# A change to a kernel

A Trainium2 kernel in Tile for eight cores. Each change is traced through the code before it is run; then its result is given, and at the end why.

## The inputs

From the reference program:

~~~python
kernel_name = 'mk_seq_preln_d1_jaxref_r8_d7b363'
_drawn_inputs = setup_float32
def setup_float32(seed: int=0):
    np.random.seed(seed)
    _w = jnp.asarray
    def _L0_attn_setup():
        import jax, jax.numpy as jnp
        import numpy as np
        NUM_HEADS = 16
        DIM = 128
        key = jax.random.key(0)
        kx, kwq, kbq, kwk, kbk = jax.random.split(key, 5)
        B, N, C = (2, 256, DIM)
        s = 1.0 / np.sqrt(C)
        return {'x': jax.random.normal(kx, (B, N, C), dtype=jnp.float32), 'Wq': jax.random.normal(kwq, (C, C), dtype=jnp.float32) * s, 'bq': jax.random.normal(kbq, (C,), dtype=jnp.float32) * 0.01, 'Wk': jax.random.normal(kwk, (C, C), dtype=jnp.float32) * s, 'bk': jax.random.normal(kbk, (C,), dtype=jnp.float32) * 0.01}
    _L0_attn_in = _L0_attn_setup()
    def _L0_ffn_setup():
        import jax, jax.numpy as jnp
        import numpy as np
        D_MODEL = 128
        N_EXPERTS = 8
        TOP_K = 2
        FFN_HIDDEN = 4 * D_MODEL
        key = jax.random.key(0)
        ks = jax.random.split(key, 6)
        def xavier(k, shape):
            fan_in, fan_out = (shape[-2], shape[-1])
            lim = jnp.sqrt(6.0 / (fan_in + fan_out))
            return jax.random.uniform(k, shape, jnp.float32, -lim, lim)
        x = jax.random.normal(ks[0], (4, 256, D_MODEL), jnp.float32)
        w_gate = xavier(ks[1], (N_EXPERTS, D_MODEL))
        W1 = xavier(ks[2], (N_EXPERTS, D_MODEL, FFN_HIDDEN))
        b1 = jnp.zeros((N_EXPERTS, FFN_HIDDEN), jnp.float32)
        W2 = xavier(ks[3], (N_EXPERTS, FFN_HIDDEN, D_MODEL))
        b2 = jnp.zeros((N_EXPERTS, D_MODEL), jnp.float32)
        return {'x': x, 'w_gate': w_gate, 'W1': W1, 'b1': b1, 'W2': W2, 'b2': b2}
    _L0_ffn_in = _L0_ffn_setup()
    _d = {'L0_attn_x': _L0_attn_in['x'], 'L0_attn_Wq': _L0_attn_in['Wq'], 'L0_attn_bq': _L0_attn_in['bq'], 'L0_attn_Wk': _L0_attn_in['Wk'], 'L0_attn_bk': _L0_attn_in['bk'], 'L0_ffn_w_gate': _L0_ffn_in['w_gate'], 'L0_ffn_W1': _L0_ffn_in['W1'], 'L0_ffn_b1': _L0_ffn_in['b1'], 'L0_ffn_W2': _L0_ffn_in['W2'], 'L0_ffn_b2': _L0_ffn_in['b2']}
    _x0 = _d['L0_attn_x']
    _d['L0_attn_x'] = jax.random.normal(jax.random.fold_in(jax.random.key(0), 1), (4, 512, 128), dtype=_x0.dtype)
    del _x0
    return _d
def setup_float32(seed=0):
    import zlib
    import numpy as np
    out = dict(_drawn_inputs(seed))
    spreads = {'L0_ffn_b1': (0.0, 0.1), 'L0_ffn_b2': (0.0, 0.1)}
    factors = {'L0_attn_bq': 37.686, 'L0_attn_bk': 3.684}
    for name, (base, spread) in spreads.items():
        noise = np.random.default_rng([zlib.crc32(name.encode()), seed]).standard_normal(out[name].shape)
        drawn = base * np.exp(spread * noise) if base else spread * noise
        out[name] = jnp.asarray(drawn.astype(out[name].dtype))
    for name, factor in factors.items():
        out[name] = (out[name] * factor).astype(out[name].dtype)
    return out
def setup_inputs():
    return {k: jnp.asarray(v).astype(jnp.bfloat16) for k, v in setup_float32(0).items()}
~~~

## The kernel

This version passes the check below.

~~~python
import numpy as np
import ml_dtypes
from concourse import mybir, bass
AF = mybir.ActivationFunctionType
ALU = mybir.AluOpType
AX = mybir.AxisListType
BF = mybir.dt.bfloat16
F32 = mybir.dt.float32
I32 = mybir.dt.int32
SCALE = 128.0 ** -0.5
EPS = 1e-5
def input_shard_spec():
    return {"L0_attn_x": (("core_a", "core_b"), None, None)}
def kernel(tc, ins, outs):
    nc = tc.nc
    out = outs[0]
    with (
        tc.sbuf_pool(name="cst", bufs=1) as cst,
        tc.sbuf_pool(name="wk", bufs=2) as wk,
        tc.psum_pool(name="ps_s", bufs=2) as ps_s,
        tc.psum_pool(name="ps_a", bufs=2) as ps_a,
        tc.psum_pool(name="ps_m", bufs=2) as ps_m,
    ):
        x_sb = cst.tile([128, 2, 2, 128], BF, name="x_sb")
        nc.sync.dma_start(out=x_sb[:], in_=ins["L0_attn_x"][0].rearrange("(h p t) d -> p h t d", h=2, t=2))
        half = nc.vector.partition_id() % 2
        c128 = np.zeros((128, 132), np.float32)
        c128[:, :128] = np.eye(128)
        for j in range(4):
            c128[:, 128 + j] = ((np.arange(128) % 32) // 8 == j)
        c_dr = nc.inline_tensor(c128.astype(ml_dtypes.bfloat16), name="c_ident")
        cb = cst.tile([128, 132], BF, name="cb")
        nc.scalar.dma_start(out=cb[:], in_=c_dr[:, :])
        ident = cb[:, 0:128]
        wkq = cst.tile([128, 2, 128], BF, name="wkq")
        nc.sync.dma_start(out=wkq[:, 0, :], in_=ins["L0_attn_Wk"][:, :])
        nc.scalar.dma_start(out=wkq[:, 1, :], in_=ins["L0_attn_Wq"][:, :])
        brow = cst.tile([1, 2, 128], BF, name="brow")
        nc.gpsimd.dma_start(out=brow[:, 0, :], in_=ins["L0_attn_bk"][:].unsqueeze(0))
        nc.gpsimd.dma_start(out=brow[:, 1, :], in_=ins["L0_attn_bq"][:].unsqueeze(0))
        wg = cst.tile([8, 128], BF, name="wg")
        nc.gpsimd.dma_start(out=wg[:], in_=ins["L0_ffn_w_gate"][:, :])
        w1 = cst.tile([128, 8, 512], BF, name="w1")
        nc.sync.dma_start(out=w1[:], in_=ins["L0_ffn_W1"].rearrange("e d h -> d e h"))
        w2 = cst.tile([128, 8, 4, 128], BF, name="w2")
        nc.sync.dma_start(out=w2[:], in_=ins["L0_ffn_W2"].rearrange("e (p c) d -> p e c d", c=4))
        b1t = cst.tile([128, 2, 512], BF, name="b1t")
        nc.gpsimd.dma_start(out=b1t[0:128:32, :, :], in_=ins["L0_ffn_b1"].rearrange("(s g) h -> g s h", g=4))
        b2r = cst.tile([1, 1024], BF, name="b2r")
        nc.gpsimd.dma_start(out=b2r[:], in_=ins["L0_ffn_b2"][:, :].flatten().unsqueeze(0))
        nc.scalar.preload_act_table_set("natural_log_exp_and_others")
        ones = cst.tile([128, 128], BF, name="ones")
        nc.vector.memset(ones[:], 1.0)
        epst = cst.tile([128, 1], F32, name="epst")
        nc.vector.memset(epst[:], EPS)
        tri = cst.tile([128, 8, 8], F32, name="tri")
        nc.gpsimd.memset(tri[:], 0.0)
        for e in range(1, 8):
            nc.gpsimd.memset(tri[:, e, 0:e], 1.0)
        en = cst.tile([128, 8], F32, name="en")
        nc.gpsimd.memset(en[:], float(np.exp(1.0)))
        mhalf = cst.tile([128, 1], F32, name="mhalf")
        nc.gpsimd.memset(mhalf[:], -0.5)
        mskf = cst.tile([128, 4], F32, name="mskf")
        nc.vector.tensor_copy(mskf[:], cb[:, 128:132])
        kT = cst.tile([128, 4, 128], BF, name="kT")
        vaug = cst.tile([128, 4, 16, 10], BF, name="vaug")
        nc.gpsimd.memset(vaug[:, :, :, 8:10], 1.0)
        qm = cst.tile([128, 2, 4, 128], BF, name="qm")
        xown = cst.tile([128, 2, 128], BF, name="xown")
        wgT = cst.tile([128, 8], BF, name="wgT")
        pt = ps_m.tile([128, 8], BF, name="m")
        nc.tensor.transpose(pt[:], wg[:], ident[0:8, 0:8])
        nc.vector.tensor_copy(wgT[:], pt[:])
        def ln1_tile(i):
            hsel = half if i < 2 else 1 - half
            t = i % 2
            xs = x_sb[:, bass.ds(hsel, 1), t, :].squeeze(1)
            st = wk.tile([128, 6], F32, name="st")
            mv = wk.tile([128, 2], F32, name="mv")
            nc.vector.bn_stats(st[:], xs)
            nc.vector.bn_aggr(mv[:], st[:])
            lg = wk.tile([128, 1], F32, name="lg")
            nc.scalar.activation(lg[:], mv[:, 1:2], AF.Ln, bias=epst[:])
            rs = wk.tile([128, 1], F32, name="rs")
            nc.scalar.activation(rs[:], lg[:], AF.Exp, scale=-0.5)
            xn = wk.tile([128, 128], BF, name="xn")
            nc.vector.tensor_scalar(xn[:], xs, mv[:, 0:1], rs[:], op0=ALU.subtract, op1=ALU.mult)
            p = ps_m.tile([128, 128], BF, name="m")
            nc.tensor.transpose(p[:], xn[:], ident)
            xnT = wk.tile([128, 128], BF, name="xnT")
            nc.vector.tensor_copy(xnT[:], p[:])
            pq = ps_m.tile([128, 3, 128], F32, name="m")
            nc.tensor.matmul(pq[:, 0, :], lhsT=brow[:, 0, :], rhs=ones[0:1, :], start=True, stop=False, skip_group_check=True)
            nc.tensor.matmul(pq[:, 0, :], lhsT=wkq[:, 0, :], rhs=xnT[:], start=False, stop=True, skip_group_check=True)
            if i < 2:
                nc.tensor.matmul(pq[:, 1, :], lhsT=brow[:, 1, :], rhs=ones[0:1, :], start=False, stop=False, skip_group_check=True)
                nc.tensor.matmul(pq[:, 1, :], lhsT=wkq[:, 1, :], rhs=xnT[:], start=False, stop=True, skip_group_check=True)
            nc.tensor.matmul(pq[:, 2, :], lhsT=ones[0:1, :], rhs=brow[:, 0, :], start=False, stop=False, skip_group_check=True)
            nc.tensor.matmul(pq[:, 2, :], lhsT=xnT[:], rhs=wkq[:, 0, :], start=False, stop=True, skip_group_check=True)
            nc.vector.tensor_copy(kT[:, i, :], pq[:, 0, :])
            if i < 2:
                for j in range(4):
                    nc.vector.tensor_scalar(qm[:, t, j, :], pq[:, 1, :], mskf[:, j:j + 1], None, op0=ALU.mult)
            nc.vector.tensor_copy(vaug[:, i, :, 0:8], pq[:, 2, :].rearrange("p (h d) -> p h d", d=8))
            if i < 2:
                nc.vector.tensor_copy(xown[:, t, :], xs)
        for i in range(4):
            ln1_tile(i)
        def attention(t):
            av = ps_a.tile([128, 16, 10], F32, name="acc")
            first = True
            for kc in range(4):
                for gp in range(2):
                    s = ps_s.tile([128, 2, 4, 128], F32, name="s")
                    for g2 in range(2):
                        g = 2 * gp + g2
                        nc.tensor.matmul(
                            s[:, g2, :, :], lhsT=kT[32 * g:32 * g + 32, kc, :], rhs=qm[32 * g:32 * g + 32, t, :, :],
                            start=True, stop=True, skip_group_check=True)
                    p = wk.tile([128, 8, 128], BF, name="p")
                    nc.scalar.activation(p[:], s[:].rearrange("p a b c -> p (a b) c"), AF.Exp, scale=SCALE)
                    for hh in range(8):
                        h = gp * 8 + hh
                        nc.tensor.matmul(av[:, h, 0:9], lhsT=p[:, hh, :], rhs=vaug[:, kc, h, 0:9],
                                         start=first, stop=(kc == 3), skip_group_check=True)
                        first = False
            return av
        def post_attention(t, av):
            rc = wk.tile([128, 16], F32, name="rc")
            nc.vector.reciprocal(rc[:], av[:, :, 8])
            x2 = wk.tile([128, 128], F32, name="x2")
            nc.vector.tensor_tensor(out=x2[:].rearrange("p (h d) -> p h d", d=8), in0=av[:, :, 0:8],
                                    in1=rc[:].unsqueeze(2).to_broadcast([128, 16, 8]), op=ALU.mult)
            nc.vector.tensor_tensor(out=x2[:], in0=x2[:], in1=xown[:, t, :], op=ALU.add)
            st = wk.tile([128, 6], F32, name="st2")
            mv = wk.tile([128, 2], F32, name="mv2")
            nc.vector.bn_stats(st[:], x2[:])
            nc.vector.bn_aggr(mv[:], st[:])
            ve = wk.tile([128, 1], F32, name="ve2")
            nc.vector.tensor_scalar(ve[:], mv[:, 1:2], EPS, None, op0=ALU.add)
            rs = wk.tile([128, 1], F32, name="rs2")
            nc.gpsimd.tensor_tensor(out=rs[:], in0=ve[:], in1=mhalf[:], op=ALU.pow)
            xn = wk.tile([128, 128], BF, name="xn2")
            nc.vector.tensor_scalar(xn[:], x2[:], mv[:, 0:1], rs[:], op0=ALU.subtract, op1=ALU.mult)
            p = ps_m.tile([128, 128], BF, name="m")
            nc.tensor.transpose(p[:], xn[:], ident)
            xnT = wk.tile([128, 128], BF, name="xn2T")
            nc.vector.tensor_copy(xnT[:], p[:])
            lgp = ps_m.tile([128, 8], F32, name="m")
            nc.tensor.matmul(lgp[:], lhsT=xnT[:], rhs=wgT[:], start=True, stop=True, skip_group_check=True)
            lg = wk.tile([128, 8], F32, name="lg2")
            nc.vector.tensor_copy(lg[:], lgp[:])
            mx = wk.tile([128, 1], F32, name="mx")
            nc.vector.reduce_max(mx[:], lg[:], axis=AX.X)
            ls = wk.tile([128, 8], F32, name="ls")
            nc.vector.tensor_scalar(ls[:], lg[:], mx[:], None, op0=ALU.subtract)
            ex = wk.tile([128, 8], F32, name="ex")
            nc.gpsimd.tensor_tensor(out=ex[:], in0=en[:], in1=ls[:], op=ALU.pow)
            sm = wk.tile([128, 1], F32, name="sm")
            nc.vector.reduce_sum(sm[:], ex[:], axis=AX.X)
            rsm = wk.tile([128, 1], F32, name="rsm")
            nc.vector.reciprocal(rsm[:], sm[:])
            lj = lg[:].unsqueeze(1).to_broadcast([128, 8, 8])
            le = lg[:].unsqueeze(2).to_broadcast([128, 8, 8])
            gt = wk.tile([128, 8, 8], F32, name="gt")
            nc.vector.tensor_tensor(out=gt[:], in0=lj, in1=le, op=ALU.is_gt)
            eq = wk.tile([128, 8, 8], F32, name="eq")
            nc.vector.tensor_tensor(out=eq[:], in0=lj, in1=le, op=ALU.is_equal)
            nc.vector.tensor_tensor(out=eq[:], in0=eq[:], in1=tri[:], op=ALU.mult)
            nc.vector.tensor_tensor(out=gt[:], in0=gt[:], in1=eq[:], op=ALU.add)
            rk = wk.tile([128, 8], F32, name="rk")
            nc.vector.reduce_sum(rk[:], gt[:], axis=AX.X)
            cw = wk.tile([128, 8], F32, name="cw")
            nc.vector.tensor_scalar(cw[:], rk[:], 1.5, rsm[:], op0=ALU.is_lt, op1=ALU.mult)
            nc.vector.tensor_tensor(out=cw[:], in0=cw[:], in1=ex[:], op=ALU.mult)
            return x2, xnT, cw
        mine = cst.tile([128, 2, 128], BF, name="mine")
        every = cst.tile([128, 8, 2, 128], BF, name="every")
        def ffn(t, x2, xnT, cw):
            acc = x2
            for eh in range(2):
                y = ps_a.tile([128, 4, 128], F32, name="acc")
                nc.tensor.matmul(y[:].rearrange("p e d -> p (e d)"), lhsT=ones[0:1, :], rhs=b2r[0:1, eh * 512:eh * 512 + 512],
                                 start=True, stop=False, skip_group_check=True)
                for ep in range(2):
                    hps = ps_s.tile([128, 2, 4, 128], F32, name="s")
                    for e2 in range(2):
                        e = eh * 4 + ep * 2 + e2
                        g, sl = e % 4, e // 4
                        for c in range(4):
                            nc.tensor.matmul(hps[:, e2, c, :], lhsT=b1t[32 * g:32 * g + 1, sl, c::4], rhs=ones[32 * g:32 * g + 1, :],
                                             start=(c == 0), stop=False, skip_group_check=True)
                    for e2 in range(2):
                        e = eh * 4 + ep * 2 + e2
                        for c in range(4):
                            nc.tensor.matmul(hps[:, e2, c, :], lhsT=w1[:, e, c::4], rhs=xnT[:],
                                             start=False, stop=True, skip_group_check=True)
                    ge = wk.tile([128, 8, 128], BF, name="ge")
                    nc.scalar.activation(ge[:], hps[:].rearrange("p a b c -> p (a b) c"), AF.Gelu)
                    for e2 in range(2):
                        e = eh * 4 + ep * 2 + e2
                        for c in range(4):
                            nc.tensor.matmul(y[:, ep * 2 + e2, :], lhsT=ge[:, e2 * 4 + c, :], rhs=w2[:, e, c, :],
                                             start=False, stop=(c == 3), skip_group_check=True)
                for e4 in range(4):
                    e = eh * 4 + e4
                    last = e == 7
                    nacc = mine[:, t, :] if last else wk.tile([128, 128], F32, name="accs")[:]
                    nc.vector.scalar_tensor_tensor(out=nacc, in0=y[:, e4, :], scalar=cw[:, e:e + 1], in1=acc[:] if acc is x2 else acc,
                                                   op0=ALU.mult, op1=ALU.add)
                    acc = nacc
        avA = attention(0)
        rA = post_attention(0, avA)
        avB = attention(1)
        nc.scalar.preload_act_table(AF.Gelu)
        rB = post_attention(1, avB)
        ffn(0, *rA)
        ffn(1, *rB)
        with tc.collective(replica_groups=[list(range(8))], shared_outs=[every[:]], sems=1) as cc:
            (recv,) = cc.sems
            cc.remote_dma_broadcast_einops(every[:].rearrange("p r t d -> p r (t d)"), mine[:].rearrange("p t d -> p (t d)"),
                                           remote_sem=recv, repeat="R p f -> S p R f")
            cc.wait_inc(recv, 16, acquire=[every[:]])
        nc.sync.dma_start(out=out.rearrange("b (h p t) d -> p (b h) t d", h=2, t=2), in_=every[:])
~~~

## The check

Each version is built for the chip and then run in the instruction-level simulator with its race detector on. The run must end, and the outputs must be finite and agree with the reference within bounds. A version can fail by a data race, a semaphore race, a deadlock, NaN or inf, wrong values, a read of memory that it has not written, or a refusal by the build. The simulator fills memory that was never written with NaN and refuses most reads of bytes that still belong to an earlier tile. Tile gives a tile its slot at its first write; tiles of one tag take their slots in the order in which the code first writes them, while other ready work may be reordered; a deadlock over slots is found when the kernel is built. The race detector takes semaphore waits and drains, with what follows from them, as order. Queue order serves between TensorE's matmuls and transposes, except in the row-tile case below; on another engine it does not order a compute instruction's write after an earlier compute instruction's read, whatever the distance. It also counts as data races, when nothing orders them, two engines on one PSUM bank and 32-partition quadrant, reads included; two matmuls from different row tiles of one tiling mode into one bank and quadrant; and two Pool instructions in which different Q7 cores both read or both write the same 16 partitions, the cores being counted from each operand's start partition. A wait on an engine's compute instruction covers its earlier compute instructions. Most reads of SBUF or PSUM bytes last written under another tensor's name are refused, padding included.

## Change 1, to the kernel above

~~~diff
--- before.py
+++ after.py
@@ -4,9 +4,9 @@
 AF = mybir.ActivationFunctionType
 ALU = mybir.AluOpType
 AX = mybir.AxisListType
+ET = mybir.EngineType
 BF = mybir.dt.bfloat16
 F32 = mybir.dt.float32
-I32 = mybir.dt.int32
 SCALE = 128.0 ** -0.5
 EPS = 1e-5
 def input_shard_spec():
@@ -21,205 +21,329 @@
         tc.psum_pool(name="ps_a", bufs=2) as ps_a,
         tc.psum_pool(name="ps_m", bufs=2) as ps_m,
     ):
-        x_sb = cst.tile([128, 2, 2, 128], BF, name="x_sb")
-        nc.sync.dma_start(out=x_sb[:], in_=ins["L0_attn_x"][0].rearrange("(h p t) d -> p h t d", h=2, t=2))
-        half = nc.vector.partition_id() % 2
-        c128 = np.zeros((128, 132), np.float32)
-        c128[:, :128] = np.eye(128)
-        for j in range(4):
-            c128[:, 128 + j] = ((np.arange(128) % 32) // 8 == j)
-        c_dr = nc.inline_tensor(c128.astype(ml_dtypes.bfloat16), name="c_ident")
-        cb = cst.tile([128, 132], BF, name="cb")
-        nc.scalar.dma_start(out=cb[:], in_=c_dr[:, :])
-        ident = cb[:, 0:128]
-        wkq = cst.tile([128, 2, 128], BF, name="wkq")
-        nc.sync.dma_start(out=wkq[:, 0, :], in_=ins["L0_attn_Wk"][:, :])
-        nc.scalar.dma_start(out=wkq[:, 1, :], in_=ins["L0_attn_Wq"][:, :])
-        brow = cst.tile([1, 2, 128], BF, name="brow")
-        nc.gpsimd.dma_start(out=brow[:, 0, :], in_=ins["L0_attn_bk"][:].unsqueeze(0))
-        nc.gpsimd.dma_start(out=brow[:, 1, :], in_=ins["L0_attn_bq"][:].unsqueeze(0))
-        wg = cst.tile([8, 128], BF, name="wg")
-        nc.gpsimd.dma_start(out=wg[:], in_=ins["L0_ffn_w_gate"][:, :])
-        w1 = cst.tile([128, 8, 512], BF, name="w1")
-        nc.sync.dma_start(out=w1[:], in_=ins["L0_ffn_W1"].rearrange("e d h -> d e h"))
-        w2 = cst.tile([128, 8, 4, 128], BF, name="w2")
-        nc.sync.dma_start(out=w2[:], in_=ins["L0_ffn_W2"].rearrange("e (p c) d -> p e c d", c=4))
-        b1t = cst.tile([128, 2, 512], BF, name="b1t")
-        nc.gpsimd.dma_start(out=b1t[0:128:32, :, :], in_=ins["L0_ffn_b1"].rearrange("(s g) h -> g s h", g=4))
-        b2r = cst.tile([1, 1024], BF, name="b2r")
-        nc.gpsimd.dma_start(out=b2r[:], in_=ins["L0_ffn_b2"][:, :].flatten().unsqueeze(0))
-        nc.scalar.preload_act_table_set("natural_log_exp_and_others")
-        ones = cst.tile([128, 128], BF, name="ones")
-        nc.vector.memset(ones[:], 1.0)
-        epst = cst.tile([128, 1], F32, name="epst")
-        nc.vector.memset(epst[:], EPS)
-        tri = cst.tile([128, 8, 8], F32, name="tri")
-        nc.gpsimd.memset(tri[:], 0.0)
-        for e in range(1, 8):
-            nc.gpsimd.memset(tri[:, e, 0:e], 1.0)
-        en = cst.tile([128, 8], F32, name="en")
-        nc.gpsimd.memset(en[:], float(np.exp(1.0)))
-        mhalf = cst.tile([128, 1], F32, name="mhalf")
-        nc.gpsimd.memset(mhalf[:], -0.5)
-        mskf = cst.tile([128, 4], F32, name="mskf")
-        nc.vector.tensor_copy(mskf[:], cb[:, 128:132])
-        kT = cst.tile([128, 4, 128], BF, name="kT")
-        vaug = cst.tile([128, 4, 16, 10], BF, name="vaug")
-        nc.gpsimd.memset(vaug[:, :, :, 8:10], 1.0)
-        qm = cst.tile([128, 2, 4, 128], BF, name="qm")
-        xown = cst.tile([128, 2, 128], BF, name="xown")
-        wgT = cst.tile([128, 8], BF, name="wgT")
-        pt = ps_m.tile([128, 8], BF, name="m")
-        nc.tensor.transpose(pt[:], wg[:], ident[0:8, 0:8])
-        nc.vector.tensor_copy(wgT[:], pt[:])
-        def ln1_tile(i):
-            hsel = half if i < 2 else 1 - half
-            t = i % 2
-            xs = x_sb[:, bass.ds(hsel, 1), t, :].squeeze(1)
-            st = wk.tile([128, 6], F32, name="st")
-            mv = wk.tile([128, 2], F32, name="mv")
-            nc.vector.bn_stats(st[:], xs)
-            nc.vector.bn_aggr(mv[:], st[:])
-            lg = wk.tile([128, 1], F32, name="lg")
-            nc.scalar.activation(lg[:], mv[:, 1:2], AF.Ln, bias=epst[:])
-            rs = wk.tile([128, 1], F32, name="rs")
-            nc.scalar.activation(rs[:], lg[:], AF.Exp, scale=-0.5)
-            xn = wk.tile([128, 128], BF, name="xn")
-            nc.vector.tensor_scalar(xn[:], xs, mv[:, 0:1], rs[:], op0=ALU.subtract, op1=ALU.mult)
-            p = ps_m.tile([128, 128], BF, name="m")
-            nc.tensor.transpose(p[:], xn[:], ident)
-            xnT = wk.tile([128, 128], BF, name="xnT")
-            nc.vector.tensor_copy(xnT[:], p[:])
-            pq = ps_m.tile([128, 3, 128], F32, name="m")
-            nc.tensor.matmul(pq[:, 0, :], lhsT=brow[:, 0, :], rhs=ones[0:1, :], start=True, stop=False, skip_group_check=True)
-            nc.tensor.matmul(pq[:, 0, :], lhsT=wkq[:, 0, :], rhs=xnT[:], start=False, stop=True, skip_group_check=True)
-            if i < 2:
-                nc.tensor.matmul(pq[:, 1, :], lhsT=brow[:, 1, :], rhs=ones[0:1, :], start=False, stop=False, skip_group_check=True)
-                nc.tensor.matmul(pq[:, 1, :], lhsT=wkq[:, 1, :], rhs=xnT[:], start=False, stop=True, skip_group_check=True)
-            nc.tensor.matmul(pq[:, 2, :], lhsT=ones[0:1, :], rhs=brow[:, 0, :], start=False, stop=False, skip_group_check=True)
-            nc.tensor.matmul(pq[:, 2, :], lhsT=xnT[:], rhs=wkq[:, 0, :], start=False, stop=True, skip_group_check=True)
-            nc.vector.tensor_copy(kT[:, i, :], pq[:, 0, :])
-            if i < 2:
+        everyA = cst.tile([128, 8, 128], BF, name="everyA")
+        everyB = cst.tile([128, 8, 128], BF, name="everyB")
+        mineA = cst.tile([128, 128], BF, name="mineA")
+        mineB = cst.tile([128, 128], BF, name="mineB")
+        with tc.manual_schedule(engines={ET.PE, ET.Activation, ET.DVE, ET.Pool, ET.SP}):
+            half = nc.vector.snap(nc.vector.partition_id() % 2)
+            halfp = nc.gpsimd.snap(nc.gpsimd.partition_id() % 2)
+            x_sb = cst.tile([128, 2, 2, 128], BF, name="x_sb")
+            nc.sync.dma_start(out=x_sb[:], in_=ins["L0_attn_x"][0].rearrange("(h p t) d -> p h t d", h=2, t=2))
+            nc.scalar.preload_act_table_set("natural_log_exp_and_others")
+            wkq = cst.tile([128, 2, 128], BF, name="wkq")
+            nc.scalar.dma_start(out=wkq[:, 1, :], in_=ins["L0_attn_Wq"][:, :])
+            c_dr = nc.inline_tensor(np.eye(128, dtype=np.float32).astype(ml_dtypes.bfloat16), name="c_ident")
+            ident = cst.tile([128, 128], BF, name="ident")
+            nc.sync.dma_start(out=ident[:], in_=c_dr[:, :])
+            nc.sync.dma_start(out=wkq[:, 0, :], in_=ins["L0_attn_Wk"][:, :])
+            m4 = np.zeros((4, 128), np.float32)
+            for j in range(4):
+                m4[j] = ((np.arange(128) % 32) // 8 == j)
+            m4_dr = nc.inline_tensor(m4.astype(ml_dtypes.bfloat16), name="c_m4")
+            bq4 = cst.tile([4, 2, 128], BF, name="bq4")
+            nc.scalar.dma_start(out=bq4[:, 0, :], in_=ins["L0_attn_bq"][:].unsqueeze(0).to_broadcast([4, 128]))
+            nc.sync.dma_start(out=bq4[:, 1, :], in_=m4_dr[:, :])
+            bkr = cst.tile([1, 128], BF, name="bkr")
+            nc.sync.dma_start(out=bkr[:], in_=ins["L0_attn_bk"][:].unsqueeze(0))
+            wg = cst.tile([8, 128], BF, name="wg")
+            nc.sync.dma_start(out=wg[:], in_=ins["L0_ffn_w_gate"][:, :])
+            b2t = cst.tile([8, 128], BF, name="b2t")
+            nc.sync.dma_start(out=b2t[:], in_=ins["L0_ffn_b2"][:, :])
+            b1r = cst.tile([64, 128], BF, name="b1r")
+            for r in range(2):
+                nc.sync.dma_start(out=b1r[32 * r:32 * r + 32, :], in_=ins["L0_ffn_b1"].rearrange("e (c p) -> (e c) p", c=4))
+            w1 = cst.tile([128, 8, 512], BF, name="w1")
+            nc.sync.dma_start(out=w1[:], in_=ins["L0_ffn_W1"].rearrange("e d h -> d e h"))
+            w2 = cst.tile([128, 8, 4, 128], BF, name="w2")
+            nc.sync.dma_start(out=w2[:], in_=ins["L0_ffn_W2"].rearrange("e (c p) d -> p e c d", c=4))
+            ones = cst.tile([1, 512], BF, name="ones")
+            nc.vector.memset(ones[:], 1.0)
+            epst = cst.tile([128, 1], F32, name="epst")
+            nc.vector.memset(epst[:], EPS)
+            mhalf = cst.tile([128, 1], F32, name="mhalf")
+            nc.vector.memset(mhalf[:], -0.5)
+            kT = cst.tile([128, 4, 128], BF, name="kT")
+            vaug = cst.tile([128, 4, 16, 10], BF, name="vaug")
+            qm = cst.tile([128, 2, 4, 128], BF, name="qm")
+            xown = cst.tile([128, 2, 128], BF, name="xown")
+            wqm = cst.tile([128, 4, 4, 32], BF, name="wqm")
+            nc.gpsimd.memset(wqm[:], 0.0)
+            for j in range(4):
+                nc.gpsimd.tensor_copy(wqm[:, j, :, 8 * j:8 * j + 8],
+                                      wkq[:, 1, :].rearrange("p (g c) -> p g c", g=4)[:, :, 8 * j:8 * j + 8])
+            bqm = cst.tile([4, 128], BF, name="bqm")
+            nc.gpsimd.tensor_tensor(out=bqm[:], in0=bq4[:, 0, :], in1=bq4[:, 1, :], op=ALU.mult)
+            nc.gpsimd.memset(vaug[:, :, :, 8:10], 1.0)
+            def xs_v(i):
+                return x_sb[:, bass.ds(half if i < 2 else 1 - half, 1), i % 2, :].squeeze(1)
+            def xs_g(i):
+                return x_sb[:, bass.ds(halfp if i < 2 else 1 - halfp, 1), i % 2, :].squeeze(1)
+            st = cst.tile([128, 4, 6], F32, name="st")
+            mv = cst.tile([128, 4, 2], F32, name="mv")
+            lg = cst.tile([128, 4], F32, name="lg")
+            rs = cst.tile([128, 4], F32, name="rs")
+            xn = cst.tile([128, 4, 128], BF, name="xn")
+            xnT = cst.tile([128, 4, 128], BF, name="xnT")
+            nc.vector.bn_stats(st[:, 0, :], xs_v(0))
+            nc.vector.bn_stats(st[:, 1, :], xs_v(1))
+            nc.vector.bn_aggr(mv[:, 0, :], st[:, 0, :])
+            nc.scalar.activation(lg[:, 0:1], mv[:, 0, 1:2], AF.Ln, bias=epst[:])
+            nc.scalar.activation(rs[:, 0:1], lg[:, 0:1], AF.Exp, scale=-0.5)
+            nc.vector.bn_stats(st[:, 2, :], xs_v(2))
+            nc.vector.bn_stats(st[:, 3, :], xs_v(3))
+            for i in range(1, 4):
+                nc.vector.bn_aggr(mv[:, i, :], st[:, i, :])
+            nc.scalar.activation(lg[:, 1:4], mv[:, 1:4, 1], AF.Ln, bias=epst[:])
+            nc.scalar.activation(rs[:, 1:4], lg[:, 1:4], AF.Exp, scale=-0.5)
+            nc.vector.tensor_scalar(xn[:, 0, :], xs_v(0), mv[:, 0, 0:1], rs[:, 0:1], op0=ALU.subtract, op1=ALU.mult)
+            for i in range(1, 4):
+                eng = nc.vector if i == 1 else nc.gpsimd
+                eng.tensor_scalar(xn[:, i, :], (xs_v if i == 1 else xs_g)(i), mv[:, i, 0:1], rs[:, i:i + 1], op0=ALU.subtract, op1=ALU.mult)
+            nc.gpsimd.tensor_copy(xown[:, 0, :], xs_g(0))
+            nc.gpsimd.tensor_copy(xown[:, 1, :], xs_g(1))
+            def q_bias(pq):
+                nc.tensor.matmul(pq[:].rearrange("p j n -> p (j n)"), lhsT=bqm[:], rhs=ident[0:4, 0:4].unsqueeze(2).to_broadcast([4, 4, 128]),
+                                 start=True, stop=False, skip_group_check=True)
+            def q_proj(pq, t):
                 for j in range(4):
-                    nc.vector.tensor_scalar(qm[:, t, j, :], pq[:, 1, :], mskf[:, j:j + 1], None, op0=ALU.mult)
-            nc.vector.tensor_copy(vaug[:, i, :, 0:8], pq[:, 2, :].rearrange("p (h d) -> p h d", d=8))
-            if i < 2:
-                nc.vector.tensor_copy(xown[:, t, :], xs)
-        for i in range(4):
-            ln1_tile(i)
-        def attention(t):
-            av = ps_a.tile([128, 16, 10], F32, name="acc")
-            first = True
-            for kc in range(4):
-                for gp in range(2):
-                    s = ps_s.tile([128, 2, 4, 128], F32, name="s")
-                    for g2 in range(2):
-                        g = 2 * gp + g2
-                        nc.tensor.matmul(
-                            s[:, g2, :, :], lhsT=kT[32 * g:32 * g + 32, kc, :], rhs=qm[32 * g:32 * g + 32, t, :, :],
-                            start=True, stop=True, skip_group_check=True)
-                    p = wk.tile([128, 8, 128], BF, name="p")
-                    nc.scalar.activation(p[:], s[:].rearrange("p a b c -> p (a b) c"), AF.Exp, scale=SCALE)
-                    for hh in range(8):
-                        h = gp * 8 + hh
-                        nc.tensor.matmul(av[:, h, 0:9], lhsT=p[:, hh, :], rhs=vaug[:, kc, h, 0:9],
-                                         start=first, stop=(kc == 3), skip_group_check=True)
-                        first = False
-            return av
-        def post_attention(t, av):
-            rc = wk.tile([128, 16], F32, name="rc")
-            nc.vector.reciprocal(rc[:], av[:, :, 8])
-            x2 = wk.tile([128, 128], F32, name="x2")
-            nc.vector.tensor_tensor(out=x2[:].rearrange("p (h d) -> p h d", d=8), in0=av[:, :, 0:8],
-                                    in1=rc[:].unsqueeze(2).to_broadcast([128, 16, 8]), op=ALU.mult)
-            nc.vector.tensor_tensor(out=x2[:], in0=x2[:], in1=xown[:, t, :], op=ALU.add)
-            st = wk.tile([128, 6], F32, name="st2")
-            mv = wk.tile([128, 2], F32, name="mv2")
-            nc.vector.bn_stats(st[:], x2[:])
-            nc.vector.bn_aggr(mv[:], st[:])
-            ve = wk.tile([128, 1], F32, name="ve2")
-            nc.vector.tensor_scalar(ve[:], mv[:, 1:2], EPS, None, op0=ALU.add)
-            rs = wk.tile([128, 1], F32, name="rs2")
-            nc.gpsimd.tensor_tensor(out=rs[:], in0=ve[:], in1=mhalf[:], op=ALU.pow)
-            xn = wk.tile([128, 128], BF, name="xn2")
-            nc.vector.tensor_scalar(xn[:], x2[:], mv[:, 0:1], rs[:], op0=ALU.subtract, op1=ALU.mult)
-            p = ps_m.tile([128, 128], BF, name="m")
-            nc.tensor.transpose(p[:], xn[:], ident)
-            xnT = wk.tile([128, 128], BF, name="xn2T")
-            nc.vector.tensor_copy(xnT[:], p[:])
-            lgp = ps_m.tile([128, 8], F32, name="m")
-            nc.tensor.matmul(lgp[:], lhsT=xnT[:], rhs=wgT[:], start=True, stop=True, skip_group_check=True)
-            lg = wk.tile([128, 8], F32, name="lg2")
-            nc.vector.tensor_copy(lg[:], lgp[:])
-            mx = wk.tile([128, 1], F32, name="mx")
-            nc.vector.reduce_max(mx[:], lg[:], axis=AX.X)
-            ls = wk.tile([128, 8], F32, name="ls")
-            nc.vector.tensor_scalar(ls[:], lg[:], mx[:], None, op0=ALU.subtract)
-            ex = wk.tile([128, 8], F32, name="ex")
-            nc.gpsimd.tensor_tensor(out=ex[:], in0=en[:], in1=ls[:], op=ALU.pow)
-            sm = wk.tile([128, 1], F32, name="sm")
-            nc.vector.reduce_sum(sm[:], ex[:], axis=AX.X)
-            rsm = wk.tile([128, 1], F32, name="rsm")
-            nc.vector.reciprocal(rsm[:], sm[:])
-            lj = lg[:].unsqueeze(1).to_broadcast([128, 8, 8])
-            le = lg[:].unsqueeze(2).to_broadcast([128, 8, 8])
-            gt = wk.tile([128, 8, 8], F32, name="gt")
-            nc.vector.tensor_tensor(out=gt[:], in0=lj, in1=le, op=ALU.is_gt)
-            eq = wk.tile([128, 8, 8], F32, name="eq")
-            nc.vector.tensor_tensor(out=eq[:], in0=lj, in1=le, op=ALU.is_equal)
-            nc.vector.tensor_tensor(out=eq[:], in0=eq[:], in1=tri[:], op=ALU.mult)
-            nc.vector.tensor_tensor(out=gt[:], in0=gt[:], in1=eq[:], op=ALU.add)
-            rk = wk.tile([128, 8], F32, name="rk")
-            nc.vector.reduce_sum(rk[:], gt[:], axis=AX.X)
-            cw = wk.tile([128, 8], F32, name="cw")
-            nc.vector.tensor_scalar(cw[:], rk[:], 1.5, rsm[:], op0=ALU.is_lt, op1=ALU.mult)
-            nc.vector.tensor_tensor(out=cw[:], in0=cw[:], in1=ex[:], op=ALU.mult)
-            return x2, xnT, cw
-        mine = cst.tile([128, 2, 128], BF, name="mine")
-        every = cst.tile([128, 8, 2, 128], BF, name="every")
-        def ffn(t, x2, xnT, cw):
-            acc = x2
-            for eh in range(2):
-                y = ps_a.tile([128, 4, 128], F32, name="acc")
-                nc.tensor.matmul(y[:].rearrange("p e d -> p (e d)"), lhsT=ones[0:1, :], rhs=b2r[0:1, eh * 512:eh * 512 + 512],
+                    nc.tensor.matmul(pq[:, j, :], lhsT=wqm[:, j, :, :].rearrange("p g c -> p (g c)"), rhs=xnT[:, t, :],
+                                     start=False, stop=True, skip_group_check=True)
+            pt0 = ps_m.tile([128, 128], BF, name="m")
+            nc.tensor.transpose(pt0[:], xn[:, 0, :], ident[:])
+            nc.vector.tensor_copy(xnT[:, 0, :], pt0[:])
+            pq = ps_a.tile([128, 4, 128], F32, name="acc")
+            q_bias(pq)
+            pk = ps_m.tile([128, 2, 128], F32, name="m")
+            nc.tensor.matmul(pk[:, 0, :], lhsT=bkr[:], rhs=ones[0:1, 0:128], start=True, stop=False, skip_group_check=True)
+            nc.tensor.matmul(pk[:, 1, :], lhsT=ones[0:1, 0:128], rhs=bkr[:], start=False, stop=False, skip_group_check=True)
+            nc.tensor.matmul(pk[:, 0, :], lhsT=wkq[:, 0, :], rhs=xnT[:, 0, :], start=False, stop=True, skip_group_check=True)
+            q_proj(pq, 0)
+            nc.tensor.matmul(pk[:, 1, :], lhsT=xnT[:, 0, :], rhs=wkq[:, 0, :], start=False, stop=True, skip_group_check=True)
+            nc.vector.tensor_copy(kT[:, 0, :], pk[:, 0, :])
+            nc.vector.tensor_copy(qm[:, 0, 0:2, :], pq[:, 0:2, :])
+            nc.scalar.activation(qm[:, 0, 2:4, :], pq[:, 2:4, :], AF.Copy)
+            nc.vector.tensor_copy(vaug[:, 0, :, 0:8], pk[:, 1, :].rearrange("p (h d) -> p h d", d=8))
+            def rest_T():
+                pt = ps_m.tile([128, 3, 128], BF, name="m")
+                for i in range(1, 4):
+                    nc.tensor.transpose(pt[:, i - 1, :], xn[:, i, :], ident[:])
+                nc.vector.tensor_copy(xnT[:, 1:4, :], pt[:])
+            def rest_K():
+                p = ps_m.tile([128, 3, 128], F32, name="m")
+                pf = p[:].rearrange("p a b -> p (a b)")
+                nc.tensor.matmul(pf, lhsT=bkr[:], rhs=ones[0:1, 0:384], start=True, stop=False, skip_group_check=True)
+                nc.tensor.matmul(pf, lhsT=wkq[:, 0, :], rhs=xnT[:, 1:4, :].rearrange("p a b -> p (a b)"), start=False, stop=True, skip_group_check=True)
+                nc.vector.tensor_copy(kT[:, 1:4, :], p[:])
+            def rest_V():
+                p = ps_m.tile([128, 3, 128], F32, name="m")
+                nc.tensor.matmul(p[:], lhsT=ones[0:1, 0:128], rhs=bkr[:].unsqueeze(1).to_broadcast([1, 3, 128]),
                                  start=True, stop=False, skip_group_check=True)
-                for ep in range(2):
-                    hps = ps_s.tile([128, 2, 4, 128], F32, name="s")
-                    for e2 in range(2):
-                        e = eh * 4 + ep * 2 + e2
-                        g, sl = e % 4, e // 4
-                        for c in range(4):
-                            nc.tensor.matmul(hps[:, e2, c, :], lhsT=b1t[32 * g:32 * g + 1, sl, c::4], rhs=ones[32 * g:32 * g + 1, :],
-                                             start=(c == 0), stop=False, skip_group_check=True)
-                    for e2 in range(2):
-                        e = eh * 4 + ep * 2 + e2
-                        for c in range(4):
-                            nc.tensor.matmul(hps[:, e2, c, :], lhsT=w1[:, e, c::4], rhs=xnT[:],
-                                             start=False, stop=True, skip_group_check=True)
-                    ge = wk.tile([128, 8, 128], BF, name="ge")
-                    nc.scalar.activation(ge[:], hps[:].rearrange("p a b c -> p (a b) c"), AF.Gelu)
-                    for e2 in range(2):
-                        e = eh * 4 + ep * 2 + e2
-                        for c in range(4):
-                            nc.tensor.matmul(y[:, ep * 2 + e2, :], lhsT=ge[:, e2 * 4 + c, :], rhs=w2[:, e, c, :],
-                                             start=False, stop=(c == 3), skip_group_check=True)
-                for e4 in range(4):
-                    e = eh * 4 + e4
-                    last = e == 7
-                    nacc = mine[:, t, :] if last else wk.tile([128, 128], F32, name="accs")[:]
-                    nc.vector.scalar_tensor_tensor(out=nacc, in0=y[:, e4, :], scalar=cw[:, e:e + 1], in1=acc[:] if acc is x2 else acc,
-                                                   op0=ALU.mult, op1=ALU.add)
-                    acc = nacc
-        avA = attention(0)
-        rA = post_attention(0, avA)
-        avB = attention(1)
-        nc.scalar.preload_act_table(AF.Gelu)
-        rB = post_attention(1, avB)
-        ffn(0, *rA)
-        ffn(1, *rB)
-        with tc.collective(replica_groups=[list(range(8))], shared_outs=[every[:]], sems=1) as cc:
-            (recv,) = cc.sems
-            cc.remote_dma_broadcast_einops(every[:].rearrange("p r t d -> p r (t d)"), mine[:].rearrange("p t d -> p (t d)"),
-                                           remote_sem=recv, repeat="R p f -> S p R f")
-            cc.wait_inc(recv, 16, acquire=[every[:]])
-        nc.sync.dma_start(out=out.rearrange("b (h p t) d -> p (b h) t d", h=2, t=2), in_=every[:])
+                for i in range(1, 4):
+                    nc.tensor.matmul(p[:, i - 1, :], lhsT=xnT[:, i, :], rhs=wkq[:, 0, :], start=False, stop=True, skip_group_check=True)
+                for i in range(1, 4):
+                    nc.vector.tensor_copy(vaug[:, i, :, 0:8], p[:, i - 1, :].rearrange("p (h d) -> p h d", d=8))
+            def q_B():
+                p = ps_m.tile([128, 4, 128], F32, name="m")
+                q_bias(p)
+                q_proj(p, 1)
+                nc.vector.tensor_copy(qm[:, 1, :, :], p[:])
+            tri = cst.tile([128, 8, 8], F32, name="tri")
+            en = cst.tile([128, 8], F32, name="en")
+            wgT = cst.tile([128, 8], BF, name="wgT")
+            def late_const():
+                nc.gpsimd.memset(tri[:], 0.0)
+                for e in range(1, 8):
+                    nc.gpsimd.memset(tri[:, e, 0:e], 1.0)
+                nc.gpsimd.memset(en[:], float(np.exp(1.0)))
+                pt = ps_m.tile([128, 8], BF, name="m")
+                nc.tensor.transpose(pt[:], wg[:], ident[0:8, 0:8])
+                nc.vector.tensor_copy(wgT[:], pt[:])
+            batches = [(t, kc, gp) for t in range(2) for kc in range(4) for gp in range(2)]
+            stiles, ptiles, av = {}, {}, {}
+            def emit_S(i):
+                t, kc, gp = batches[i]
+                s = ps_s.tile([128, 2, 4, 128], F32, name="s")
+                for g2 in range(2):
+                    g = 2 * gp + g2
+                    nc.tensor.matmul(s[:, g2, :, :], lhsT=kT[32 * g:32 * g + 32, kc, :], rhs=qm[32 * g:32 * g + 32, t, :, :],
+                                     start=True, stop=True, skip_group_check=True)
+                stiles[i] = s
+            def emit_exp(i):
+                s = stiles[i]
+                p = wk.tile([128, 8, 128], BF, name="p")
+                nc.scalar.activation(p[:], s[:].rearrange("p a b c -> p (a b) c"), AF.Exp, scale=SCALE)
+                ptiles[i] = p
+            def emit_AV(i):
+                t, kc, gp = batches[i]
+                if kc == 0 and gp == 0:
+                    av[t] = ps_a.tile([128, 16, 10], F32, name="acc")
+                a, p = av[t], ptiles[i]
+                for hh in range(8):
+                    h = gp * 8 + hh
+                    nc.tensor.matmul(a[:, h, 0:9], lhsT=p[:, hh, :], rhs=vaug[:, kc, h, 0:9],
+                                     start=(kc == 0 and h == 0), stop=(kc == 3), skip_group_check=True)
+            R = {}
+            def post1(t):
+                rc = wk.tile([128, 16], F32, name="rc")
+                nc.vector.reciprocal(rc[:], av[t][:, :, 8])
+                x2 = wk.tile([128, 128], F32, name="x2")
+                nc.vector.tensor_tensor(out=x2[:].rearrange("p (h d) -> p h d", d=8), in0=av[t][:, :, 0:8],
+                                        in1=rc[:].unsqueeze(2).to_broadcast([128, 16, 8]), op=ALU.mult)
+                nc.vector.tensor_tensor(out=x2[:], in0=x2[:], in1=xown[:, t, :], op=ALU.add)
+                st2 = wk.tile([128, 6], F32, name="st2")
+                mv2 = wk.tile([128, 2], F32, name="mv2")
+                nc.vector.bn_stats(st2[:], x2[:])
+                nc.vector.bn_aggr(mv2[:], st2[:])
+                rs2 = wk.tile([128, 1], F32, name="rs2")
+                nc.gpsimd.scalar_tensor_tensor(out=rs2[:], in0=mv2[:, 1:2], scalar=EPS, in1=mhalf[:], op0=ALU.add, op1=ALU.pow)
+                xn2 = wk.tile([128, 128], BF, name="xn2")
+                nc.vector.tensor_scalar(xn2[:], x2[:], mv2[:, 0:1], rs2[:], op0=ALU.subtract, op1=ALU.mult)
+                R[t] = [x2, xn2]
+            def post2(t):
+                x2, xn2 = R[t]
+                p = ps_m.tile([128, 128], BF, name="m")
+                nc.tensor.transpose(p[:], xn2[:], ident[:])
+                x2T = wk.tile([128, 128], BF, name="xn2T")
+                nc.vector.tensor_copy(x2T[:], p[:])
+                R[t].append(x2T)
+            def gate(t):
+                x2, xn2, x2T = R[t]
+                lgp = ps_m.tile([128, 8], F32, name="m")
+                nc.tensor.matmul(lgp[:], lhsT=x2T[:], rhs=wgT[:], start=True, stop=True, skip_group_check=True)
+                lg2 = wk.tile([128, 8], F32, name="lg2")
+                nc.vector.tensor_copy(lg2[:], lgp[:])
+                mx = wk.tile([128, 1], F32, name="mx")
+                nc.vector.reduce_max(mx[:], lg2[:], axis=AX.X)
+                ls = wk.tile([128, 8], F32, name="ls")
+                nc.vector.tensor_scalar(ls[:], lg2[:], mx[:], None, op0=ALU.subtract)
+                ex = wk.tile([128, 8], F32, name="ex")
+                nc.gpsimd.tensor_tensor(out=ex[:], in0=en[:], in1=ls[:], op=ALU.pow)
+                lj = lg2[:].unsqueeze(1).to_broadcast([128, 8, 8])
+                le = lg2[:].unsqueeze(2).to_broadcast([128, 8, 8])
+                gt = wk.tile([128, 8, 8], F32, name="gt")
+                nc.vector.tensor_tensor(out=gt[:], in0=lj, in1=le, op=ALU.is_gt)
+                eq = wk.tile([128, 8, 8], F32, name="eq")
+                nc.vector.tensor_tensor(out=eq[:], in0=lj, in1=le, op=ALU.is_equal)
+                nc.vector.tensor_tensor(out=eq[:], in0=eq[:], in1=tri[:], op=ALU.mult)
+                nc.vector.tensor_tensor(out=gt[:], in0=gt[:], in1=eq[:], op=ALU.add)
+                rk = wk.tile([128, 8], F32, name="rk")
+                nc.vector.reduce_sum(rk[:], gt[:], axis=AX.X)
+                sm = wk.tile([128, 1], F32, name="sm")
+                nc.vector.reduce_sum(sm[:], ex[:], axis=AX.X)
+                rsm = wk.tile([128, 1], F32, name="rsm")
+                nc.vector.reciprocal(rsm[:], sm[:])
+                cw = wk.tile([128, 8], F32, name="cw")
+                nc.vector.tensor_scalar(cw[:], rk[:], 1.5, rsm[:], op0=ALU.is_lt, op1=ALU.mult)
+                nc.vector.tensor_tensor(out=cw[:], in0=cw[:], in1=ex[:], op=ALU.mult)
+                cwb = wk.tile([128, 8], BF, name="cwb")
+                nc.vector.tensor_copy(cwb[:], cw[:])
+                pc = ps_m.tile([8, 128], BF, name="m")
+                nc.tensor.transpose(pc[:], cwb[:], ident[:])
+                cwT = wk.tile([8, 128], BF, name="cwT")
+                nc.vector.tensor_copy(cwT[:], pc[:])
+                pb = ps_m.tile([128, 128], F32, name="m")
+                nc.tensor.matmul(pb[:], lhsT=cwT[:], rhs=b2t[:], start=True, stop=True, skip_group_check=True)
+                acc0 = wk.tile([128, 128], F32, name="acc0")
+                nc.vector.tensor_tensor(out=acc0[:], in0=x2[:], in1=pb[:], op=ALU.add)
+                R[t] += [cw, acc0]
+            def w1_bias(h, e, r):
+                nc.tensor.matmul(h, lhsT=b1r[32 * r:32 * r + 32, :],
+                                 rhs=ident[32 * r:32 * r + 32, 32 * r + 4 * e:32 * r + 4 * e + 4].unsqueeze(2).to_broadcast([32, 4, 128]),
+                                 start=True, stop=False, skip_group_check=True)
+            def w1_main(h, e, x2T):
+                for c in range(4):
+                    nc.tensor.matmul(h[:, c, :], lhsT=w1[:, e, 128 * c:128 * c + 128], rhs=x2T[:],
+                                     start=False, stop=True, skip_group_check=True)
+            hA = cst.tile([128, 8, 4, 128], BF, name="hA")
+            def preA(e):
+                h = ps_m.tile([128, 4, 128], F32, name="m")
+                w1_bias(h[:], e, 0)
+                w1_main(h, e, R[0][2])
+                nc.vector.tensor_copy(hA[:, e, :, :], h[:])
+            extras = {
+                0: [rest_T, rest_K, rest_V],
+                1: [late_const],
+                2: [q_B],
+                8: [lambda: post1(0)],
+                9: [lambda: post2(0)],
+                10: [lambda: preA(0)],
+                11: [lambda: preA(1), lambda: preA(2)],
+                12: [lambda: preA(3), lambda: gate(0)],
+                13: [lambda: preA(4), lambda: preA(5)],
+                14: [lambda: preA(6), lambda: preA(7)],
+            }
+            emit_S(0)
+            emit_S(1)
+            rest_T()
+            rest_K()
+            rest_V()
+            extras[0] = []
+            emit_exp(0)
+            for i in range(16):
+                if i + 1 < 16:
+                    emit_exp(i + 1)
+                if i + 2 < 16:
+                    emit_S(i + 2)
+                emit_AV(i)
+                for f in extras.get(i, []):
+                    f()
+            nc.scalar.preload_act_table(AF.Gelu)
+            yA = {}
+            def w2_main(y, e4, e, ge):
+                for c in range(4):
+                    nc.tensor.matmul(y[:, e4, :], lhsT=ge[:, c, :], rhs=w2[:, e, c, :],
+                                     start=(e4 == 0 and c == 0), stop=(c == 3), skip_group_check=True)
+            def combine(t, y, e4, e, acc, mine):
+                nacc = mine[:] if e == 7 else wk.tile([128, 128], F32, name="accs")[:]
+                nc.vector.scalar_tensor_tensor(out=nacc, in0=y[:, e4, :], scalar=R[t][3][:, e:e + 1], in1=acc,
+                                               op0=ALU.mult, op1=ALU.add)
+                return nacc
+            geA = []
+            for q in range(4):
+                ge = wk.tile([128, 2, 4, 128], BF, name="ge")
+                nc.scalar.activation(ge[:], hA[:, 2 * q:2 * q + 2, :, :], AF.Gelu)
+                geA.append(ge)
+                if q == 0:
+                    post1(1)
+                if q % 2 == 0:
+                    y = ps_a.tile([128, 4, 128], F32, name="acc")
+                    yA[q // 2] = y
+                for e2 in range(2):
+                    w2_main(yA[q // 2], 2 * (q % 2) + e2, 2 * q + e2, ge[:, e2])
+                if q == 1:
+                    post2(1)
+            hB = {}
+            def w1B(q):
+                h = ps_s.tile([128, 2, 4, 128], F32, name="s")
+                for e2 in range(2):
+                    w1_bias(h[:, e2], 2 * q + e2, e2)
+                for e2 in range(2):
+                    w1_main(h[:, e2], 2 * q + e2, R[1][2])
+                hB[q] = h
+            accA = R[0][4][:]
+            for e in range(8):
+                accA = combine(0, yA[e // 4], e % 4, e, accA, mineA)
+            w1B(0)
+            w1B(1)
+            gate(1)
+            accB = R[1][4][:]
+            geB, yB = {}, {}
+            for q in range(4):
+                ge = wk.tile([128, 2, 4, 128], BF, name="ge")
+                nc.scalar.activation(ge[:], hB[q][:], AF.Gelu)
+                if q + 2 < 4:
+                    w1B(q + 2)
+                if q % 2 == 0:
+                    yB[q // 2] = ps_a.tile([128, 4, 128], F32, name="acc")
+                for e2 in range(2):
+                    w2_main(yB[q // 2], 2 * (q % 2) + e2, 2 * q + e2, ge[:, e2])
+                for e2 in range(2):
+                    accB = combine(1, yB[q // 2], 2 * (q % 2) + e2, 2 * q + e2, accB, mineB)
+        ov = out.rearrange("b (h p t) d -> p (b h) t d", h=2, t=2)
+        for t, (mn, ev) in enumerate(((mineA, everyA), (mineB, everyB))):
+            with tc.collective(replica_groups=[list(range(8))], shared_outs=[ev[:]], sems=1) as cc:
+                (recv,) = cc.sems
+                cc.remote_dma_broadcast_einops(ev[:], mn[:], remote_sem=recv, repeat="R p f -> S p R f")
+                cc.wait_inc(recv, 16, acquire=[ev[:]])
+            nc.sync.dma_start(out=ov[:, :, t, :], in_=ev[:])
~~~

### Trace

1. Hunks in order.
- Header: `ET` added, unused `I32` removed.
- Body: a `tc.manual_schedule` over five engines fixes the issue order; `half` and `halfp` are snapped on DVE and Pool.
- Constants: `wqm`, `bqm`, `b1r`, `b2t`, `bkr` replace `mskf`, `brow`, `b1t`, `b2r`; `ones` shrinks to one row.
- Projection: tile 0 goes first, tiles 1..3 are batched in `rest_T`, `rest_K`, `rest_V`.
- Attention: 16 batches software-pipelined (tags `s`, `p`, `acc`), with `extras` between.
- FFN: token tile A passes through `hA`, B through `ps_s`; b2 moves into `gate`.
- Tail: one collective becomes two, with `mineA/everyA` and `mineB/everyB`.

2. PSUM total. `s` is 4096 B, two banks, times 2 = 4; `acc` one bank times 2; `m` one bank times 2. The sum is 8 banks. The largest `m` tile, [128,4,128] F32, is exactly 2048 B. In SBUF, `w1`, `w2` and `hA` are 8 KiB each; the rest is small.

3. Query masks. Out of `q_bias`: sum over k of bqm[k,m]·ident[k,j] = bqm[j,m], which is bq times mask row j. `wqm[:, j, :, 8 * j:8 * j + 8]` keeps columns 32g+8j..+7, the same mask as `(np.arange(128) % 32) // 8 == j`. So pq[:,j,:] is the masked query. The zeros come from `nc.gpsimd.memset(wqm[:], 0.0)`, whose operands, like the copies after it, start at partition 0, so each Q7 core overwrites its own rows.

4. Accumulation bits. `pk[:,0]` starts and clears the bank; `pk[:,1]` with start=False finds clear bits and overwrites. The wkq matmuls then add. The Trainium skill's PSUM page allows this for disjoint columns when only the first matmul in the bank starts. `rest_K` and `rest_V` open with a bias over all 384 columns. For `av`, only kc=0, h=0 starts; h=8 (gp=1) finds clear bits. Column 9 is neither written nor read. For `y`, e4=0, c=0 starts, and e4=1..3 overwrite first at c=0. Sound.

5. Is the split evacuation of `pq` a bank conflict? DVE reads `pq[:, 0:2, :]` and ACT reads `pq[:, 2:4, :]`, one bank and all quadrants. The two are accesses to one tile by two engines; Tile tracks dependencies by bank within a tensor and serializes such pairs. A fixed order does not take away the waits. It costs time only.

6. Row tiles. `emit_S` puts g=2gp+g2 in bank g2 of the slot. Batch i and i+2 share a slot and gp, and the exp between them is waited for. `w1B` uses r=e2 in bank e2, so the two K=32 biases lie in different banks. In `preA`, r=0 always. A K=32 bias followed by K=128 in one bank is a different tiling mode, outside the different-row-tiles-of-one-mode case that counts as a race.

7. FFN indices. `b1r` row 4e+c holds b1[e,128c+p]; rhs `ident[32r.., 32r+4e : +4]` selects it into h[p,c,n]. At e=7 the columns are 32r+28..32r+31, in range. w1 columns 128c+p and w2's `"e (c p) d -> p e c d"` agree on the hidden index. `ge[:, c, :]` on `ge[:, e2]` is [128,128]. For b2, pb = cwT.T @ b2t = sum of cw_e·b2_e, exactly what the old per-expert bias gave after weighting. The extra bf16 rounding (hA, cwb) is of the order of roundings already present, and lies after routing for cwb; routing inputs are unchanged in form.

8. Names before reads. `rest_*` run before the loop and `extras[0]` is emptied, so kT 1..3 exist before `emit_S(2)` at i=0. `q_B` at i=2 writes qm[:,1] before `emit_S(8)` at i=6. `late_const` (i=1) precedes `gate(0)` (i=12). R[0] gains x2T at i=9, before preA(0) at i=10; R[t][3] is cw and R[t][4] acc0. R[1][2] is appended by `post2(1)` at q=1, before `w1B(0)`.

9. Does a slot wait close a cycle under fixed order? `acc` sequence: pq, av0, av1, yA0, yA1, yB0, yB1. av1 (i=8) takes pq's slot, copied out long before. yA0 at q=0 takes av0's, whose readers are `post1(0)` at i=8. yA1 at q=2 takes av1's, whose readers are `post1(1)`, issued at q=0. yB0 and yB1 follow the combine loop for A. No wait points forward.

10. `p`: exp(i+1) needs p(i-1), read by AV(i-1), already issued on PE. `s`: S(i+2) needs exp(i), issued. At the ends, i=0 needs exp(0); i=15 issues only AV. `m`: each tile is read by DVE right after its writes; in `gate`, PE waits on DVE and Pool for cwb, but nothing in that chain waits on a later PE instruction. Pool's pow waits only for earlier DVE and Pool work.

11. `ge`: geA q=2 takes the slot of q=0, read by w2 already issued; geB q=0 takes geA q=2's. `w1B(2)` waits for the Gelu of hB[0], issued just before. `accs`: combine e writes a slot whose last reader was combine e-1 on DVE, issued earlier. The chain ends in mineA or mineB at e==7.

12. New operands. `nc.gpsimd.tensor_scalar` reads SBUF only. `nc.gpsimd.scalar_tensor_tensor` with `op1=ALU.pow` also has SBUF operands; pow on Pool is in use already as tensor_tensor. Whether the builder takes this three-operand form on Pool, the Trainium skill does not say; nothing printed refuses it. `acc0` has one PSUM input. Copy is a filler function in every table set, so the ACT copy needs no set change.

13. Tail. `ev[:]` is [128,8,128] and `mn[:]` [128,128], matching `ov[:, :, t, :]`. Each collective declares its own sem and shared out, and waits 16 as before. Could peers' second increments meet the first wait? Each block takes its own `sems=1` and receives into its own buffer, and peers wait for its ready signals; no printed line makes one count serve both.

14. Weighing: no fault follows from the lines. The riskiest new access is the pair of reads of `pq` by DVE and ACT, closed by per-bank tracking within one tile. Residual doubt lies in the Pool three-operand pow and the two collectives. The version is expected to pass.

Verdict before the run: it passes the check (chance of passing: 77 in 100).

### Result

The version was refused by the build.

~~~text
ValueError: I-381: Engine Pool is invalid for TensorScalarPtr instruction. Must be DVE. A scalar_tensor_tensor runs only on the Vector engine (DVE), and the compiler refuses the program. Use nc.vector.scalar_tensor_tensor
~~~

## Trying a fix

The build refuses a TensorScalarPtr instruction on engine Pool and says that a scalar_tensor_tensor runs only on DVE. The changed `post1` issues `nc.gpsimd.scalar_tensor_tensor(out=rs2[:], ...)`, which folds the add of `EPS` and the power of `mhalf` into one instruction. The old kernel issued two: `nc.vector.tensor_scalar` for the add into `ve`, then `nc.gpsimd.tensor_tensor` with `ALU.pow`. The fold set off the error; step 12 left the form open. The repair has to supply (variance + EPS) to the power -0.5 without this form on Pool. The split of the passing kernel does that and keeps pow on the engine where it is already proven. The only other scalar_tensor_tensor, in `combine`, is already on `nc.vector`, so no further place needs mending.

~~~diff
--- before.py
+++ after.py
@@ -197,5 +197,7 @@
                 nc.vector.bn_aggr(mv2[:], st2[:])
                 rs2 = wk.tile([128, 1], F32, name="rs2")
-                nc.gpsimd.scalar_tensor_tensor(out=rs2[:], in0=mv2[:, 1:2], scalar=EPS, in1=mhalf[:], op0=ALU.add, op1=ALU.pow)
+                ve2 = wk.tile([128, 1], F32, name="ve2")
+                nc.vector.tensor_scalar(ve2[:], mv2[:, 1:2], EPS, None, op0=ALU.add)
+                nc.gpsimd.tensor_tensor(out=rs2[:], in0=ve2[:], in1=mhalf[:], op=ALU.pow)
                 xn2 = wk.tile([128, 128], BF, name="xn2")
                 nc.vector.tensor_scalar(xn2[:], x2[:], mv2[:, 0:1], rs2[:], op0=ALU.subtract, op1=ALU.mult)
~~~

Both replacement instructions occur in the passing kernel with the same shapes and engines. The DVE add comes before the Pool power and the DVE normalization after it, so the fixed order closes no cycle. `ve2` adds two small SBUF slots, used once per token tile. The remaining risk is a fault the refusal hid: Pool `tensor_scalar` with pointer operands, the Pool register offset, the manual schedule or the two collectives. Passing remains more likely. Chance of passing: 77 in 100.

The patched version passed the check.

The run confirms that the split into a DVE add and a Pool `tensor_tensor` pow builds and passes with the rest of change 1 in place; the patched version was not run on a chip. The patch cures the fault. It gives up only the fused instruction, at the price of the tile `ve2` and one more DVE instruction per token tile. The Pool `tensor_scalar` lines and the two collectives passed only as parts of the whole.

## Why change 1 failed

The rule that decides the case comes from the build's message: support belongs to the instruction together with its engine, and the fused form with two tensors and a scalar is accepted on DVE alone. No shape, slot or ordering enters into it. Before the change these lines were protected because Pool ran only the two-tensor pow, while the add was a DVE instruction of its own in `post_attention`.

On a chip. The build refuses this version, so no program exists and nothing reaches a chip.

The trace in hindsight. Step 12 went wrong in its weighing. It reached the right line, but took "nothing printed refuses it" as enough. It also leaned on "pow on Pool is in use already as tensor_tensor". That shows that the ALU operation is accepted in a two-tensor instruction; it shows nothing about the engine support of a different instruction. Step 14 kept this as residual doubt but ranked the two reads of `pq` as the riskier access.

The printed code gave a hint: the old `post_attention` kept the add and the pow apart, and the one old `scalar_tensor_tensor` line, in `ffn`, used `nc.vector`. Fusing the pair on Pool made a pairing of engine and instruction that no passing line contained. The same step's `nc.gpsimd.tensor_scalar` stands unchanged in the patched version, which passed.

To carry over. When a change adds a `scalar_tensor_tensor` or moves one to another engine, check that the engine prefix is `nc.vector`: by this message the build accepts that instruction on DVE only. An ALU operation that Pool accepts in `tensor_tensor` is no evidence for the fused form.
